# A change to a kernel

A Trainium2 kernel in Tile for eight cores. Each change is traced through the code before it is run; then its result is given, and at the end why.

## The inputs

From the reference program:

~~~python
kernel_name = 'mk_xattn_seq_d2_seqx_r4_41b850'
~~~

The reference program's inputs, by name, type and shape, before any split over the cores:

~~~text
x: bfloat16 [8, 512, 256]
ctx_1024: bfloat16 [8, 1024, 256]
L0_xattn_W_qkv: bfloat16 [768, 256]
L0_xattn_b_qkv: bfloat16 [768]
L0_xattn_W_o: bfloat16 [256, 256]
L0_xattn_b_o: bfloat16 [256]
L0_xattn_ln_gamma: bfloat16 [256]
L0_xattn_ln_beta: bfloat16 [256]
L1_xattn_Wq: bfloat16 [256, 256]
L1_xattn_bq: bfloat16 [256]
L1_xattn_Wk: bfloat16 [256, 256]
L1_xattn_bk: bfloat16 [256]
L1_xattn_Wv: bfloat16 [256, 256]
L1_xattn_bv: bfloat16 [256]
L1_xattn_Wo: bfloat16 [256, 256]
L1_xattn_bo: bfloat16 [256]
L1_xattn_ln_gamma: bfloat16 [256]
L1_xattn_ln_beta: bfloat16 [256]
~~~

## The kernel

This version passes the check below.

~~~python
import concourse.bass as bass
from concourse import mybir
BF = mybir.dt.bfloat16
F32 = mybir.dt.float32
I32 = mybir.dt.int32
ALU = mybir.AluOpType
ACTF = mybir.ActivationFunctionType
AX = mybir.AxisListType
ET = mybir.EngineType
ALL8 = ("core_a", "core_b", "hbm")
GROUPS = [list(range(8))]
def input_shard_spec():
    return {"x": (ALL8, None, None), "ctx_1024": (ALL8, None, None)}
def kernel(tc, ins, outs):
    from contextlib import ExitStack
    import struct
    nc = tc.nc
    P = 128
    NQT, NKT, QB = 4, 8, 256
    two_ones = struct.unpack("<f", struct.pack("<I", 0x3F803F80))[0]
    V, A, G, T, S = nc.vector, nc.scalar, nc.gpsimd, nc.tensor, nc.sync
    with ExitStack() as es:
        const = es.enter_context(tc.tile_pool(name="const", bufs=1))
        work = es.enter_context(tc.tile_pool(name="work", bufs=2))
        pp = es.enter_context(tc.tile_pool(name="pp", bufs=7))
        es.enter_context(tc.manual_schedule(engines={ET.PE, ET.Activation, ET.DVE, ET.SP}))
        ct = lambda shape, dt, name: const.tile(shape, dt, name=name)
        wt = lambda shape, dt, name: work.tile(shape, dt, name=name, tag=name)
        wqkv = [ct([P, 2, 256], BF, f"wqkv{i}") for i in range(3)]
        wsrc = ins["L0_xattn_W_qkv"][:, :].rearrange("(t p) c -> p t c", p=P)
        ctx = [ct([P, 4, 256], BF, f"ctx{i}") for i in range(2)]
        csrc = ins["ctx_1024"][0, :, :].rearrange("(p t) c -> p t c", p=P)
        xs = [ct([P, 2, 256], BF, f"xs{i}") for i in range(2)]
        xsrc = ins["x"][0, :, :].rearrange("(p t) c -> p t c", p=P)
        bqkv = ins["L0_xattn_b_qkv"]
        csplit = lambda ap: ap.rearrange("(c p) -> c p", p=P)
        brow0 = ct([6, P], BF, "brow0")
        S.dma_start(out=ctx[0][:], in_=csrc[:, 0:4, :])
        A.dma_start(out=wqkv[1][:], in_=wsrc[:, 2:4, :])
        S.dma_start(out=xs[0][:], in_=xsrc[:, 0:2, :])
        A.dma_start(out=wqkv[0][:], in_=wsrc[:, 0:2, :])
        S.dma_start(out=brow0[:], in_=csplit(bqkv[:]))
        A.dma_start(out=ctx[1][:], in_=csrc[:, 4:8, :])
        S.dma_start(out=wqkv[2][:], in_=wsrc[:, 4:6, :])
        A.preload_act_table_set("natural_log_exp_and_others")
        S.dma_start(out=xs[1][:], in_=xsrc[:, 2:4, :])
        u32 = lambda ap: ap.bitcast(F32)
        ident = ct([P, P], BF, "ident")
        G.memset(u32(ident[:]), two_ones)
        G.affine_select(out=ident[:], in_=ident[:], compare_op=ALU.is_equal, fill=0.0, base=0,
                        pattern=[[-1, P]], channel_multiplier=1)
        wqT = [ct([P, 2, 2, 2, 4, 2, 16], BF, f"wqT{l}") for l in range(2)]
        V.memset(u32(wqT[0][:].rearrange("p c a e j f d -> p (c a e j f d)")), 0.0)
        vaug = [[ct([P, 2, 16, 32], BF, f"vaug{l}_{k}") for k in range(NKT // 2)] for l in range(2)]
        for k in range(NKT // 2):
            G.memset(u32(vaug[0][k][:].rearrange("p k h e -> p (k h) e"))[:, :, 8:16], two_ones)
        brow1 = ct([10, P], BF, "brow1")
        for k, n in enumerate(("bq", "bk", "ln_gamma", "ln_beta", "bv")):
            G.dma_start(out=brow1[2 * k:2 * k + 2, :], in_=csplit(ins["L1_xattn_" + n][:]))
        wo = [ct([P, 2, 256], BF, f"wo{l}") for l in range(2)]
        S.dma_start(out=wo[0][:], in_=ins["L0_xattn_W_o"][:, :].rearrange("(t p) c -> p t c", p=P))
        w1 = {"Wo": wo[1]}
        for n in ("Wk", "Wv", "Wq"):
            w1[n] = ct([P, 2, 256], BF, "w1" + n)
        for n in ("Wk", "Wv", "Wq", "Wo"):
            S.dma_start(out=w1[n][:], in_=ins["L1_xattn_" + n][:, :].rearrange("(t p) c -> p t c", p=P))
        bc = {}
        for n, key in (("bo0", "L0_xattn_b_o"), ("g0", "L0_xattn_ln_gamma"), ("b0", "L0_xattn_ln_beta"), ("bo1", "L1_xattn_bo")):
            bc[n] = ct([P, 256], BF, "bc_" + n)
            S.dma_start(out=bc[n][:], in_=ins[key][:].partition_broadcast(P))
        ones = ct([P, P], F32, "ones")
        G.memset(ones[:], 1.0)
        G.memset(u32(wqT[1][:].rearrange("p c a e j f d -> p (c a e j f d)")), 0.0)
        wop = [ct([P, 2, 4, 4, 32], BF, f"wop{l}") for l in range(2)]
        for l in range(2):
            G.memset(u32(wop[l][:].rearrange("p o g j e -> p (o g j e)")), 0.0)
        for k in range(NKT // 2):
            G.memset(u32(vaug[1][k][:].rearrange("p k h e -> p (k h) e"))[:, :, 8:16], two_ones)
        bT0 = ct([P, 6], F32, "bT0")
        bT1 = ct([P, 10], F32, "bT1")
        qb = [ct([P, 2, 2], F32, f"qb{l}") for l in range(2)]
        emask = ct([P, 2], F32, "emask")
        def bias_cols(l, alloc=None):
            src, n, dst = ((brow0, 6, bT0), (brow1, 10, bT1))[l]
            ps = (alloc or mtile)(n, BF)
            T.transpose(ps[:], src[:], ident[0:n, 0:n])
            V.tensor_copy(dst[:], ps[:])
            V.tensor_tensor(qb[l][:], dst[:, 0:2].unsqueeze(2).to_broadcast([P, 2, 2]),
                            emask[:].unsqueeze(1).to_broadcast([P, 2, 2]), ALU.mult)
        def copy(out, in_, eng):
            A.copy(out, in_) if eng is A else eng.tensor_copy(out, in_)
        ctxT = [ct([P, 2, 512], BF, f"ctxT{i}") for i in range(2)]
        xT = [ct([P, 2, QB], BF, f"xT{i}") for i in range(2)]
        kT = [[ct([P, 1024], BF, f"kT{l}_{a}") for a in range(2)] for l in range(2)]
        qT = [[[ct([P, 2, QB], BF, f"qT{l}_{b}_{a}") for a in range(2)] for b in range(2)] for l in range(2)]
        turn, main = [0], {}
        def on(bank, n, dt):
            return (bank if dt == F32 else bank.bitcast(dt))[:, 0:n]
        def mtile(n, dt):
            turn[0] ^= 1
            return on(main["misc"][turn[0]][:], n, dt)
        def bank(ap):
            return lambda n, dt: on(ap, n, dt)
        def t_ctx(i, c, eng, alloc=mtile):
            ps = alloc(512, BF)
            for k in range(4):
                T.transpose(ps[:, k * P:(k + 1) * P], ctx[i][:, k, c * P:(c + 1) * P], ident[:])
            copy(ctxT[i][:, c, :], ps[:], eng)
        def t_x(i, eng, alloc=mtile):
            ps = alloc(512, BF)
            for c in range(2):
                for k in range(2):
                    T.transpose(ps[:, (2 * c + k) * P:(2 * c + k + 1) * P], xs[i][:, k, c * P:(c + 1) * P], ident[:])
            copy(xT[i][:].rearrange("p c q -> p (c q)"), ps[:], eng)
        def t_w(src, dst, eng, alloc=mtile):
            ps = alloc(512, BF)
            for c in range(2):
                for o in range(2):
                    T.transpose(ps[:, (2 * c + o) * P:(2 * c + o + 1) * P], src[:, o, c * P:(c + 1) * P], ident[:])
            copy(dst[:].rearrange("p c o -> p (c o)"), ps[:], eng)
        def t_wq(src, dst, engs, halves=(0, 1), alloc=mtile):
            n = len(halves)
            ps = alloc(256 * n, BF)
            for c in range(2):
                for k, o in enumerate(halves):
                    T.transpose(ps[:, (n * c + k) * P:(n * c + k + 1) * P], src[:, o, c * P:(c + 1) * P], ident[:])
            v = ps[:].rearrange("p (c n j e d) -> p c n j e d", c=2, n=n, j=4, e=2)
            for e in range(2):
                for k, o in enumerate(halves):
                    copy(dst[:, :, o, e, :, e, :], v[:, :, k, :, e, :], engs[e])
        def t_wh(src, dst, o, eng, alloc=mtile):
            ps = alloc(256, BF)
            for c in range(2):
                T.transpose(ps[:, c * P:(c + 1) * P], src[:, o, c * P:(c + 1) * P], ident[:])
            copy(dst[:, :, o * P:(o + 1) * P], ps[:].rearrange("p (c o) -> p c o", c=2), eng)
        def evac(out, ps, scale, b, eng):
            if eng is A:
                A.activation(out, ps, ACTF.Identity, bias=b, scale=(1.0 if scale is None else scale))
            elif scale is None:
                V.tensor_scalar(out, ps, b, None, ALU.add)
            else:
                V.tensor_scalar(out, ps, scale, b, ALU.mult, ALU.add)
        def proj_k(l, a, lo, n, w, scale, eng, alloc=mtile):
            ps = alloc(n, F32)
            h, r = lo // 512, lo % 512
            for c in range(2):
                T.matmul(ps[:], w[:, c, a * P:(a + 1) * P], ctxT[h][:, c, r:r + n], start=(c == 0), stop=(c == 1))
            evac(kT[l][a][:, lo:lo + n], ps[:], scale, (bT0, bT1)[l][:, 2 + a:3 + a], eng)
        def q_mm(l, a, e, srcT, ps):
            for c in range(2):
                T.matmul(ps, wqT[l][:, c, a, e].rearrange("p j f d -> p (j f d)"), srcT[:, c, :], start=(c == 0), stop=(c == 1))
        def proj_q1(l, b, a, e, srcT, scale, eng, alloc=mtile):
            ps = alloc(QB, F32)
            q_mm(l, a, e, srcT, ps[:])
            evac(qT[l][b][a][:, e, :], ps[:], scale, qb[l][:, a, e:e + 1], eng)
        def proj_q(l, b, a, srcT, scale, alloc=mtile):
            ps = alloc(2 * QB, F32)
            for e in range(2):
                q_mm(l, a, e, srcT, ps[:, e * QB:(e + 1) * QB])
            v = ps[:].rearrange("p (e q) -> p e q", e=2)
            bias = qb[l][:, a, :].unsqueeze(2).to_broadcast([P, 2, QB])
            if scale is None:
                V.tensor_tensor(qT[l][b][a][:], v, bias, ALU.add)
            else:
                V.scalar_tensor_tensor(qT[l][b][a][:], v, scale, bias, ALU.mult, ALU.add)
        def proj_v(l, kp, w, scale, eng, alloc=mtile):
            ps = alloc(512, F32)
            for kk in range(2):
                kt = 2 * kp + kk
                for c in range(2):
                    T.matmul(ps[:, kk * 256:(kk + 1) * 256], ctxT[kt // 4][:, c, (kt % 4) * P:(kt % 4 + 1) * P], w[:, c, :], start=(c == 0), stop=(c == 1))
            o = vaug[l][kp][:, :, :, 0:16]
            v = ps[:].rearrange("p (k h d) -> p k h d", k=2, d=16)
            if scale is None:
                copy(o, v, eng)
            else:
                V.tensor_scalar(o, v, scale, None, ALU.mult)
        plain = [(g, kp) for g in range(4) for kp in range(4)]
        first = [(g, kp) for h in range(2) for g in range(2) for kp in (2 * h, 2 * h + 1)] + plain[8:]
        short = [(g, kp) for g in range(4) for kp in range(2)]
        blocks = {(0, 0): (0, 256, first), (0, 1): (256, 256, plain), (1, 0): (0, 256, plain), (1, 1): (256, 128, short), (1, 2): (384, 128, short)}
        units = [(l, b, g, kp, j) for (l, b), (_, _, order) in blocks.items() for g, kp in order for j in range(4)]
        pvord = list(range(0, 8)) + list(range(16, 24)) + list(range(8, 16)) + list(range(24, len(units)))
        steps, p0 = [], 0
        while p0 < len(units):
            n = min(2 if len(steps) % 2 else 3, len(units) - p0)
            steps.append(list(range(p0, p0 + n)))
            p0 += n
        onT, where = {}, {}
        def scores(s):
            st = main["st2"] if s % 2 else main["st3"]
            for kk in range(4):
                for i, u in enumerate(steps[s]):
                    l, b, g, kp, j = units[u]
                    q0, nq, _ = blocks[(l, b)]
                    if kk * nq < 512:
                        kt = kp * (512 // nq) + kk
                        T.matmul(st[:, i, kk * nq:(kk + 1) * nq], kT[l][g // 2][32 * j:32 * j + 32, kt * P:(kt + 1) * P],
                                 qT[l][q0 // QB][g // 2][32 * j:32 * j + 32, g % 2, q0 % QB:q0 % QB + nq], start=True, stop=True)
        def expo(s):
            n = len(steps[s])
            st = main["st2"] if s % 2 else main["st3"]
            pt = pp.tile([P, n, 512], BF, name=f"pt{s % 2}", tag=f"pt{s % 2}")
            A.activation(pt[:], st[:, 0:n], ACTF.Exp, scale=0.25)
            for i, u in enumerate(steps[s]):
                where[u] = (pt, i)
        def norm(l, b, g):
            n = blocks[(l, b)][1]
            a = main["acc"][:, 0:n]
            t1 = wt([P, n // 32, 32], F32, f"t1_{n}")
            V.transpose(t1[:].rearrange("p b e -> p (b e)"), a)
            rec = wt([P, n // 32, 1], F32, f"rec_{n}")
            V.reciprocal(rec[:], t1[:, :, 16:17])
            t2 = wt([P, n // 32, 32], BF, f"t2_{n}")
            V.tensor_tensor(t2[:], t1[:], rec[:].to_broadcast([P, n // 32, 32]), ALU.mult)
            V.transpose(onT[(l, b)][:, g, :], t2[:].rearrange("p b e -> p (b e)"))
        def pv(us):
            l, b, g = units[us[0]][:3]
            n = blocks[(l, b)][1]
            if (l, b) not in onT:
                onT[(l, b)] = ct([P, 4, n], BF, f"onT{l}_{b}")
            w = 512 // n
            for kk in range(w):
                for u in us:
                    kp, j = units[u][3:]
                    pt, i = where[u]
                    h = (g // 2) * 8 + 2 * j + g % 2
                    kt = kp * w + kk
                    T.matmul(main["acc"][32 * j:32 * j + 32, 0:n], vaug[l][kt // 2][:, kt % 2, h, :], pt[:, i, kk * n:(kk + 1) * n],
                             start=(kt == 0), stop=(kt == NKT - 1))
            if (kp + 1) * w == NKT and j == 3:
                norm(l, b, g)
        def out_proj(o, w, t, alloc=mtile):
            ps = alloc(256, F32)
            for g in range(4):
                T.matmul(ps[:], o[:, g, t * P:(t + 1) * P], w[:, g, :], start=(g == 0), stop=(g == 3))
            return ps
        woT = [ct([P, 4, 256], BF, f"woT{l}") for l in range(2)]
        woTp = [ct([P, 2, 256], BF, f"woTp{l}") for l in range(2)]
        bof = [ct([P, 256], F32, f"bof{l}") for l in range(2)]
        def wo_pad(l, src):
            for o in range(2):
                for a in range(2):
                    G.tensor_copy(wop[l][:, o, 2 * a:2 * a + 2, :, 0:16].rearrange("p e j d -> p j e d"),
                                  src[:, o, a * P:(a + 1) * P].rearrange("p (j e d) -> p j e d", e=2, d=16))
        def t_wo(l, eng):
            ps = mtile(1024, BF)
            for g in range(4):
                for o in range(2):
                    T.transpose(ps[:, (2 * g + o) * P:(2 * g + o + 1) * P], wop[l][:, o, g].rearrange("p j e -> p (j e)"), ident[:])
            copy(woT[l][:].rearrange("p g o -> p (g o)"), ps[:], eng)
        bvl = [ct([P, 2, P], BF, f"bvl{l}") for l in range(2)]
        def bv_lhs(l):
            for c in range(2):
                V.tensor_copy(bvl[l][:, c, :], (bT0[:, 4 + c:5 + c], bT1[:, 8 + c:9 + c])[l].to_broadcast([P, P]))
        def bo_fold(l, scale, bcast):
            ps = mtile(256, F32)
            for c in range(2):
                T.matmul(ps[:], bvl[l][:, c, :], woTp[l][:, c, :], start=(c == 0), stop=(c == 1))
            if scale is None:
                V.tensor_tensor(bof[l][:], ps[:], bcast[:], ALU.add)
            else:
                V.scalar_tensor_tensor(bof[l][:], ps[:], scale, bcast[:], ALU.mult, ALU.add)
        xb0 = [ct([P, 2, 256], F32, f"xb0_{b}") for b in range(2)]
        xb1 = [ct([P, 2, 256], F32, f"xb1_{b}") for b in range(2)]
        gam, tern = {}, {}
        QN = ("Wk", "Wv", "Wq", "Wo")
        part, gm = ct([P, 4], F32, "part"), ct([P, 4], F32, "gm")
        thr = ct([P, 2, 4], F32, "thr")
        def quant_sum(i):
            V.tensor_reduce(part[:, i:i + 1], w1[QN[i]][:].rearrange("p t c -> p (t c)"), AX.X, ALU.add, apply_absolute_value=True)
        def quant_thr():
            ps = mtile(4, F32)
            T.matmul(ps[:], ones[:], part[:], start=True, stop=True)
            V.tensor_scalar(gm[:], ps[:], 1.0 / 65536, None, ALU.mult)
            V.tensor_scalar(thr[:, 0, :], gm[:], 1e-5, 0.5, ALU.add, ALU.mult)
            V.tensor_scalar(thr[:, 1, :], gm[:], 1e-5, -0.5, ALU.add, ALU.mult)
            for i, n in enumerate(QN):
                gam[n] = gm[:, i:i + 1]
        def quant(i):
            n = QN[i]
            lt = wt([P, 2, 256], BF, "lt")
            V.tensor_scalar(lt[:], w1[n][:], thr[:, 1, i:i + 1], None, ALU.is_lt)
            tr = ct([P, 2, 256], BF, "tern" + n)
            fl = lambda t: t[:].rearrange("p t c -> p (t c)")
            V.scalar_tensor_tensor(fl(tr), fl(w1[n]), thr[:, 0, i:i + 1], fl(lt), ALU.is_gt, ALU.subtract)
            tern[n] = tr
        mhalf = ct([P, 2, 1], F32, "mhalf")
        G.memset(mhalf[:], -0.5)
        def rstd(var, name):
            v, r = wt([P, 2, 1], F32, name + "v"), wt([P, 2, 1], F32, name)
            G.tensor_scalar(v[:], var, 1e-5, None, ALU.add)
            G.tensor_tensor(r[:], v[:], mhalf[:], ALU.pow)
            return r
        mid = {}
        def mid0(b, tt):
            if tt == 0:
                mid[b] = wt([P, 2, 256], F32, "z"), wt([P, 2, 2], F32, "mv")
            z, mv = mid[b]
            ps = out_proj(onT[(0, b)], woT[0], tt)
            V.tensor_tensor(z[:, tt, :], ps[:], xb0[b][:, tt, :], ALU.add)
            st = wt([P, 6], F32, "st6")
            V.bn_stats(st[:], z[:, tt, :])
            V.bn_aggr(mv[:, tt, :], st[:])
        def mid1(b):
            z, mv = mid[b]
            r0 = rstd(mv[:, :, 1:2], "r0")
            mid[b] = z, mv, r0, wt([P, 2, 256], F32, "x1"), wt([P, 2, 2], F32, "mv1")
        def mid1x(b, tt):
            z, mv, r0, x1, mv1 = mid[b]
            V.tensor_scalar(x1[:, tt, :], z[:, tt, :], mv[:, tt, 0:1], r0[:, tt, :], ALU.subtract, ALU.mult)
            G.tensor_tensor(x1[:, tt, :], x1[:, tt, :], bc["g0"][:], ALU.mult)
            G.tensor_tensor(x1[:, tt, :], x1[:, tt, :], bc["b0"][:], ALU.add)
        def mid1s(b, tt):
            z, mv, r0, x1, mv1 = mid[b]
            st = wt([P, 6], F32, "st7")
            V.bn_stats(st[:], x1[:, tt, :])
            V.bn_aggr(mv1[:, tt, :], st[:])
            G.tensor_tensor(xb1[b][:, tt, :], x1[:, tt, :], bof[1][:], ALU.add)
        def mid1n(b):
            z, mv, r0, x1, mv1 = mid[b]
            r1 = rstd(mv1[:, :, 1:2], "r1")
            xn = wt([P, 2, 256], BF, "xn")
            for tt in range(2):
                V.tensor_scalar(xn[:, tt, :], x1[:, tt, :], mv1[:, tt, 0:1], r1[:, tt, :], ALU.subtract, ALU.mult)
            mid[b] = xn
        def mid2(b):
            xn = mid[b]
            xnT = wt([P, 2, QB], BF, "xnT")
            ps = mtile(2 * QB, BF)
            for c in range(2):
                for tt in range(2):
                    T.transpose(ps[:, (2 * c + tt) * P:(2 * c + tt + 1) * P], xn[:, tt, c * P:(c + 1) * P], ident[:])
            for c in range(2):
                V.tensor_scalar(xnT[:, c, :], ps[:, c * QB:(c + 1) * QB], bT1[:, 4 + c:5 + c], bT1[:, 6 + c:7 + c], ALU.mult, ALU.add)
            mid[b] = xnT
        outv = outs[0][:, :, :].rearrange("r (p t) c -> p r t c", p=P)
        def finish(b):
            q0, n, _ = blocks[(1, b)]
            nt, t0 = n // P, q0 // P
            y = ct([P, nt * 256], BF, f"y{b}")
            for tt in range(nt):
                ps = out_proj(onT[(1, b)], woT[1], tt)
                V.scalar_tensor_tensor(y[:, tt * 256:(tt + 1) * 256], ps[:], gam["Wo"], xb1[q0 // QB][:, (t0 + tt) % 2, :], ALU.mult, ALU.add)
            every = ct([P, 8, nt * 256], BF, f"every{b}")
            with tc.collective(replica_groups=GROUPS, shared_outs=[every[:]], sems=1) as cc:
                (recv,) = cc.sems
                cc.remote_dma_broadcast_einops(every[:], y[:], remote_sem=recv, repeat="R p f -> S p R f")
                cc.wait_inc(recv, 16, acquire=[every[:]])
            for r0 in range(0, 8, 4):
                S.dma_start(out=outv[:, r0:r0 + 4, t0:t0 + nt, :],
                            in_=every[:, r0:r0 + 4, :].rearrange("p r (t c) -> p r t c", c=256))
        wkT = [ct([P, 2, 256], BF, f"wkT{l}") for l in range(2)]
        wvT = [ct([P, 2, 256], BF, f"wvT{l}") for l in range(2)]
        V.tensor_reduce(emask[:], ident[:].rearrange("p (j e d) -> p e j d", j=4, e=2), AX.XY, ALU.add)
        with tc.tile_pool(name="pro", bufs=1, space=bass.MemoryType.PSUM) as pro:
            pb = [pro.tile([P, 512], F32, name=f"pb{i}") for i in range(8)]
            on_ = lambda i: bank(pb[i][:])
            t_ctx(0, 0, V, on_(0))
            t_ctx(0, 1, A, on_(1))
            t_wh(wqkv[1], wkT[0], 0, V, on_(6))
            t_x(0, A, on_(2))
            t_wq(wqkv[0], wqT[0], [V, V], (0,), on_(7))
            bias_cols(0, on_(5))
            proj_k(0, 0, 0, 256, wkT[0], None, V, on_(3))
            proj_q1(0, 0, 0, 0, xT[0], None, A, on_(4))
            proj_k(0, 0, 256, 256, wkT[0], None, A, on_(6))
            proj_q1(0, 0, 0, 1, xT[0], None, V, on_(7))
            t_wh(wqkv[1], wkT[0], 1, V, on_(5))
        psum = es.enter_context(tc.tile_pool(name="psum", bufs=1, space=bass.MemoryType.PSUM, reuse_waits="tile"))
        main["st3"] = psum.tile([P, 3, 512], F32, name="st3")
        main["st2"] = psum.tile([P, 2, 512], F32, name="st2")
        main["acc"] = psum.tile([P, 512], F32, name="accb")
        main["misc"] = [psum.tile([P, 512], F32, name=f"misc{i}") for i in range(2)]
        scores(0)
        scores(1)
        t_wq(wqkv[0], wqT[0], [V, V], (1,))
        F = lambda f, *a: (lambda: f(*a))
        v0 = lambda kp: F(proj_v, 0, kp, wvT[0], None, V)
        k0 = lambda a, h: F(proj_k, 0, a, 512 * h, 512, wkT[0], None, V)
        q0 = lambda b, a: F(proj_q, 0, b, a, xT[b], None)
        k1 = lambda a, h: (lambda: proj_k(1, a, 512 * h, 512, wkT[1], gam["Wk"], V))
        v1 = lambda kp: (lambda: proj_v(1, kp, wvT[1], gam["Wv"], V))
        q1 = lambda b, a: (lambda: proj_q(1, b, a, mid[b], gam["Wq"]))
        pvq = []
        for i in range(0, len(pvord), 5):
            for u in pvord[i:i + 5]:
                if pvq and pvq[-1][0] == i and units[pvq[-1][1][0]][:3] == units[u][:3]:
                    pvq[-1][1].append(u)
                else:
                    pvq.append((i, [u]))
        behind = [False]
        def pv_next():
            i, us = pvq[0]
            if all(u in where for u in us):
                pvq.pop(0)
                pv(us)
                behind[0] = bool(pvq) and pvq[0][0] == i
        def xb():
            bo_fold(0, None, bc["bo0"])
            for t in range(NQT):
                G.tensor_tensor(xb0[t // 2][:, t % 2, :], xs[t // 2][:, t % 2, :], bof[0][:], ALU.add)
        wo_pad(0, wo[0])
        bg = {
            0: [F(t_ctx, 1, 0, V), F(t_ctx, 1, 1, V)],
            1: [k0(0, 1)],
            2: [F(t_w, wqkv[2], wvT[0], V)],
            3: [v0(0)],
            4: [v0(1)],
            5: [pv_next, v0(2)],
            6: [v0(3)],
            7: [pv_next, k0(1, 0)],
            8: [q0(0, 1)],
            9: [pv_next, k0(1, 1)],
            10: [pv_next],
            11: [pv_next, F(t_x, 1, V)],
            12: [pv_next, q0(1, 0)],
        }
        def at(m, *fs):
            bg.setdefault(m, []).extend(fs)
        def sums(*ks):
            for k in ks:
                quant_sum(k)
        for s in range(13, 110, 2):
            at(s, pv_next)
        def bo1():
            t_w(tern["Wo"], woTp[1], V)
            bo_fold(1, gam["Wo"][:], bc["bo1"])
        tw = lambda n, dst: (lambda: t_w(tern[n], dst, V))
        for k, fs in enumerate([
            [F(bias_cols, 1), F(bv_lhs, 0)], [q0(1, 1), F(sums, 0)], [F(t_w, wo[0], woTp[0], V), F(sums, 1)], [F(t_wo, 0, V)], [F(sums, 2, 3), F(bv_lhs, 1)], [xb],
            [quant_thr], [F(quant, 0)], [F(quant, 1)], [tw("Wk", wkT[1]), F(quant, 3), lambda: wo_pad(1, tern["Wo"])], [tw("Wv", wvT[1])], [F(quant, 2)], [k1(0, 0)],
            [lambda: t_w(tern["Wo"], woTp[1], V)], [F(mid0, 0, 0)], [F(mid0, 0, 1), F(mid1, 0)], [lambda: t_wq(tern["Wq"], wqT[1], [V, V])],
            [lambda: bo_fold(1, gam["Wo"], bc["bo1"]), F(mid1x, 0, 0)], [F(mid1x, 0, 1), k1(0, 1)], [v1(0)], [F(mid1s, 0, 0), F(mid1s, 0, 1)], [v1(1)], [F(mid1n, 0)], [v1(2)], [F(mid2, 0)], [F(t_wo, 1, V)],
            [q1(0, 0)], [v1(3)], [k1(1, 0)], [k1(1, 1)], [q1(0, 1)]]):
            at(13 + k, *fs)
        at(54, F(mid0, 1, 0))
        at(55, F(mid0, 1, 1), F(mid1, 1))
        at(57, F(mid1x, 1, 0), F(mid1x, 1, 1))
        at(60, F(mid1s, 1, 0), F(mid1s, 1, 1))
        at(63, F(mid1n, 1))
        at(66, F(mid2, 1))
        at(68, q1(1, 0))
        at(70, q1(1, 1))
        at(80, F(finish, 0))
        at(93, F(finish, 1))
        ns = len(steps)
        for s in range(ns):
            expo(s)
            if s + 2 < ns:
                scores(s + 2)
            if behind[0]:
                pv_next()
            for f in bg.get(s, []):
                f()
        while pvq:
            pv_next()
        finish(2)
~~~

## The check

Each version is built for the chip and then run in the instruction-level simulator with its race detector on. The run must end, and the outputs must be finite and agree with the reference within bounds. A version can fail by a data race, a semaphore race, a deadlock, NaN or inf, wrong values, a read of memory that it has not written, or a refusal by the build. The simulator fills memory that was never written with NaN and refuses most reads of bytes that still belong to an earlier tile. Tile gives a tile its slot at its first write; tiles of one tag take their slots in the order in which the code first writes them, while other ready work may be reordered; a deadlock over slots is found when the kernel is built.

## Change 1, to the kernel above

~~~diff
--- before.py
+++ after.py
@@ -316,9 +316,10 @@
             st = wt([P, 6], F32, "st7")
             V.bn_stats(st[:], x1[:, tt, :])
             V.bn_aggr(mv1[:, tt, :], st[:])
-            G.tensor_tensor(xb1[b][:, tt, :], x1[:, tt, :], bof[1][:], ALU.add)
         def mid1n(b):
             z, mv, r0, x1, mv1 = mid[b]
+            for tt in range(2):
+                G.tensor_tensor(xb1[b][:, tt, :], x1[:, tt, :], bof[1][:], ALU.add)
             r1 = rstd(mv1[:, :, 1:2], "r1")
             xn = wt([P, 2, 256], BF, "xn")
             for tt in range(2):
@@ -382,74 +383,84 @@
         k1 = lambda a, h: (lambda: proj_k(1, a, 512 * h, 512, wkT[1], gam["Wk"], V))
         v1 = lambda kp: (lambda: proj_v(1, kp, wvT[1], gam["Wv"], V))
         q1 = lambda b, a: (lambda: proj_q(1, b, a, mid[b], gam["Wq"]))
-        pvq = []
-        for i in range(0, len(pvord), 5):
-            for u in pvord[i:i + 5]:
-                if pvq and pvq[-1][0] == i and units[pvq[-1][1][0]][:3] == units[u][:3]:
-                    pvq[-1][1].append(u)
-                else:
-                    pvq.append((i, [u]))
-        behind = [False]
+        pvq = [pvord[i:i + 4] for i in range(0, len(pvord), 4)]
         def pv_next():
-            i, us = pvq[0]
-            if all(u in where for u in us):
-                pvq.pop(0)
-                pv(us)
-                behind[0] = bool(pvq) and pvq[0][0] == i
+            if pvq and all(u in where for u in pvq[0]):
+                pv(pvq.pop(0))
+        def backlog():
+            n = 0
+            while n < len(pvq) and all(u in where for u in pvq[n]):
+                n += 1
+            return n
         def xb():
             bo_fold(0, None, bc["bo0"])
             for t in range(NQT):
                 G.tensor_tensor(xb0[t // 2][:, t % 2, :], xs[t // 2][:, t % 2, :], bof[0][:], ALU.add)
         wo_pad(0, wo[0])
-        bg = {
-            0: [F(t_ctx, 1, 0, V), F(t_ctx, 1, 1, V)],
-            1: [k0(0, 1)],
-            2: [F(t_w, wqkv[2], wvT[0], V)],
-            3: [v0(0)],
-            4: [v0(1)],
-            5: [pv_next, v0(2)],
-            6: [v0(3)],
-            7: [pv_next, k0(1, 0)],
-            8: [q0(0, 1)],
-            9: [pv_next, k0(1, 1)],
-            10: [pv_next],
-            11: [pv_next, F(t_x, 1, V)],
-            12: [pv_next, q0(1, 0)],
-        }
+        bg = {}
         def at(m, *fs):
             bg.setdefault(m, []).extend(fs)
         def sums(*ks):
             for k in ks:
                 quant_sum(k)
-        for s in range(13, 110, 2):
-            at(s, pv_next)
         def bo1():
             t_w(tern["Wo"], woTp[1], V)
             bo_fold(1, gam["Wo"][:], bc["bo1"])
         tw = lambda n, dst: (lambda: t_w(tern[n], dst, V))
-        for k, fs in enumerate([
-            [F(bias_cols, 1), F(bv_lhs, 0)], [q0(1, 1), F(sums, 0)], [F(t_w, wo[0], woTp[0], V), F(sums, 1)], [F(t_wo, 0, V)], [F(sums, 2, 3), F(bv_lhs, 1)], [xb],
-            [quant_thr], [F(quant, 0)], [F(quant, 1)], [tw("Wk", wkT[1]), F(quant, 3), lambda: wo_pad(1, tern["Wo"])], [tw("Wv", wvT[1])], [F(quant, 2)], [k1(0, 0)],
-            [lambda: t_w(tern["Wo"], woTp[1], V)], [F(mid0, 0, 0)], [F(mid0, 0, 1), F(mid1, 0)], [lambda: t_wq(tern["Wq"], wqT[1], [V, V])],
-            [lambda: bo_fold(1, gam["Wo"], bc["bo1"]), F(mid1x, 0, 0)], [F(mid1x, 0, 1), k1(0, 1)], [v1(0)], [F(mid1s, 0, 0), F(mid1s, 0, 1)], [v1(1)], [F(mid1n, 0)], [v1(2)], [F(mid2, 0)], [F(t_wo, 1, V)],
-            [q1(0, 0)], [v1(3)], [k1(1, 0)], [k1(1, 1)], [q1(0, 1)]]):
-            at(13 + k, *fs)
+        at(0, F(t_ctx, 1, 0, V), F(t_ctx, 1, 1, V))
+        at(1, k0(0, 1))
+        at(2, F(t_w, wqkv[2], wvT[0], V))
+        at(3, v0(0))
+        at(4, v0(1))
+        at(5, k0(1, 0))
+        at(6, v0(2))
+        at(7, q0(0, 1))
+        at(8, v0(3))
+        at(11, k0(1, 1))
+        at(13, F(t_x, 1, V), F(bias_cols, 1), F(bv_lhs, 0))
+        at(15, q0(1, 0))
+        at(17, q0(1, 1))
+        at(19, F(t_w, wo[0], woTp[0], V), F(sums, 0))
+        at(21, F(t_wo, 0, V), F(sums, 1))
+        at(23, xb, F(sums, 2, 3), F(bv_lhs, 1))
+        at(25, quant_thr, F(quant, 0))
+        at(27, F(mid0, 0, 0))
+        at(29, F(mid0, 0, 1), F(mid1, 0))
+        at(30, F(quant, 1))
+        at(31, tw("Wk", wkT[1]), F(mid1x, 0, 0))
+        at(32, F(quant, 3), lambda: wo_pad(1, tern["Wo"]))
+        at(33, tw("Wv", wvT[1]), F(mid1x, 0, 1))
+        at(34, F(quant, 2))
+        at(35, k1(0, 0))
+        at(37, tw("Wo", woTp[1]), F(mid1s, 0, 0), F(mid1s, 0, 1))
+        at(39, lambda: bo_fold(1, gam["Wo"], bc["bo1"]), F(mid1n, 0))
+        at(41, lambda: t_wq(tern["Wq"], wqT[1], [V, V]), F(mid2, 0))
+        at(43, q1(0, 0))
+        at(45, k1(0, 1))
+        at(47, v1(0))
+        at(49, v1(1))
+        at(51, v1(2))
+        at(53, v1(3))
         at(54, F(mid0, 1, 0))
         at(55, F(mid0, 1, 1), F(mid1, 1))
-        at(57, F(mid1x, 1, 0), F(mid1x, 1, 1))
-        at(60, F(mid1s, 1, 0), F(mid1s, 1, 1))
+        at(57, k1(1, 0), F(mid1x, 1, 0), F(mid1x, 1, 1))
+        at(59, q1(0, 1))
+        at(61, k1(1, 1), F(mid1s, 1, 0), F(mid1s, 1, 1))
         at(63, F(mid1n, 1))
-        at(66, F(mid2, 1))
-        at(68, q1(1, 0))
-        at(70, q1(1, 1))
-        at(80, F(finish, 0))
+        at(65, F(t_wo, 1, V))
+        at(67, F(mid2, 1))
+        at(69, q1(1, 0))
+        at(71, q1(1, 1))
+        at(81, F(finish, 0))
         at(93, F(finish, 1))
         ns = len(steps)
         for s in range(ns):
             expo(s)
             if s + 2 < ns:
                 scores(s + 2)
-            if behind[0]:
+            if s >= 6 and s % 2 == 0:
+                pv_next()
+            if s >= 6 and backlog() >= 2:
                 pv_next()
             for f in bg.get(s, []):
                 f()
~~~

### Trace

**1. The hunks.**
- `mid1s`/`mid1n`: the gpsimd add that writes `xb1[b]` from `x1` and `bof[1]` moves from `mid1s` to the top of `mid1n`, in a loop over both `tt`.
- `pvq`: groups of five split by (l,b,g), with a `behind` flag, become plain slices of four from `pvord`. `backlog()` counts the leading ready groups. This touches `main["acc"]`, tags `pt0`/`pt1`, `vaug` and `onT`.
- `bg`: all background work gets new step numbers. This touches the `misc` banks and `kT`, `qT`, `vaug`, `tern`, `mid`, `bof`.
- Loop: one `pv_next` at even s ≥ 6, and a second call whenever `backlog() >= 2`.

No pool, shape, DMA or collective changes.

**2. The `xb1` move.** Is `bof[1]` written before `G.tensor_tensor(xb1[b][:, tt, :], x1[:, tt, :], bof[1][:], ALU.add)`? For b=0, `mid1n` stands at 39 behind `bo_fold(1, ...)` in the same list, so the write is traced first. For b=1 it runs at 63. `mid1s` at 37 no longer touches `bof[1]`. The `x1` tag has two buffers and two tiles, so neither is recycled. The operands are SBUF F32 on gpsimd, which is legal. In order.

**3. Group contents.** Blocks hold 64, 64, 64, 32 and 32 units, 256 in all. Steps take 3 and 2 units, so step 2m starts at unit 5m and there are 103 steps, 0 to 102. Every (g,kp) has four units j=0..3, and the `pvord` swaps move multiples of eight. Hence each slice of four is exactly one (l,b,g,kp), 64 groups in all. `kp`, `j` after the loop in `pv` belong to the last unit, j=3, so `if (kp + 1) * w == NKT and j == 3:` fires norm once per g. The order is g0 kp0..3 (q0–q3), g1 (q4–q7), and so on: `acc` never holds two g at once. In each 32-row quadrant the first write is the kt=0 start; the Trainium skill's PSUM page makes the clear per bank and quadrant, so the four j groups do not clear one another.

**4. When each group is issued.** After `expo(s)`, 5m+3 units exist for s=2m and 5m+5 for s=2m+1.
- s=6 (18 units): q0. q2 needs unit 19, so the backlog is 1.
- s=7 (20): q1 and q2 ready, q1 issued.
- s=8 (23): q2; q3 needs unit 23, absent.
- s=9 (25): q3, q4, q5 ready, q3 issued.
- s=10 (28): q4, then q5, since q5 and q6 were ready.
- s=12: q6. s=14: q7. s=15 (40 units, q8 and q9 ready): q8. s=16: q9.
- From here eight steps issue five groups: q10 at 18, q11 at 20, q12 at 22, q13 at 23, q14 at 24, q15 at 26.
- So ten are done after 16, 15 after 24, 30 after 48, 45 after 72, 60 after 96; q60 at 98, q61 at 100, q62 at 102.
- `while pvq` issues q63; all its units are in `where`, so the loop ends.

**5. Does PV read `vaug` before it is written?** q0 (kp0) at 6 against `v0(0)` at 3; q1 at 7 against `v0(1)` at 4. q2 at 8 against `v0(2)` in the background of step 6. q3 at 9 against `v0(3)` in the background of step 8: one step of margin, and had q3 been ready at 8 it would have come too early, but unit 23 is made by step 9. Layer 1: q32 cannot start before 54 (30 done after 48, q30 at 50, q31 at 52), and `v1(0..3)` are at 47 to 53.

**6. Can the `pt` slots deadlock?** Seven buffers per tag mean step s has a free slot once the tiles up to s−14 have been read. If all seven slots of the tag were still held for PVs traced after `scores(s+2)`, PE would wait for `expo(s)`, which waits for PE. Step 14 needs units 0–2, read by q0 at 6. For step 17, step 3 (units 8, 9) is read by q4 at 10. For step 20, step 6 (15–17) is read by q5 at 10 and q2 at 8. In steady state the lag is about two steps, far under 14. No cycle.

**7. Scores against their inputs.** `scores(s+2)` is traced at s, ahead of the background of s.
- Unit 16 (kp2, step 6, issued at 4): `k0(0,1)` at 1.
- Unit 32 (g2, step 12, issued at 10): `k0(1,0)` at 5, `q0(0,1)` at 7.
- Unit 40 (step 16, issued at 14): `k0(1,1)` at 11.
- Unit 64 (step 25, issued at 23): `t_x(1)` at 13, `q0(1,0)` at 15. Unit 96 comes later; `q0(1,1)` at 17.
- Unit 128 (step 51, issued at 49): `k1(0,0)` at 35, `q1(0,0)` at 43. Unit 136 (step 54, at 52): `k1(0,1)` at 45.
- Unit 160 (step 64, at 62): `k1(1,0)` at 57, `q1(0,1)` at 59. Unit 168 (step 67, at 65): `k1(1,1)` at 61.
- Unit 192 (step 76, at 74): `q1(1,0)` at 69, `q1(1,1)` at 71.

Every write comes first.

**8. Readers of `onT`.** `mid0(0,0)` at 27 needs the norm of q15, issued at 26: one step early. `mid0(1,0)` at 54 needs q31, issued at 52. `finish(0)` at 81 needs q47: 45 done after 72, then 74, 76, 78, so q47 is at 78. `finish(1)` at 93 needs q55: 50 after 80, then 82, 84, 86, 87, 88, 90, so q55 is at 90. `finish(2)` follows the drain.

**9. The quantisation and fold chain.** Sums 19, 21, 23; `quant_thr` 25, which also fills `gam`; `quant` 0 at 25, 1 at 30, 3 at 32, 2 at 34. Uses: `tern["Wk"]` 31, `tern["Wo"]` 32 after its quant in the same list, `tern["Wv"]` 33, `woTp[1]` 37, `bo_fold(1)` 39, `tern["Wq"]` 41. The lookups sit in lambdas, so no early KeyError. `bias_cols(1)` at 13 precedes `bv_lhs(1)` at 23. `xb` at 23 follows `woTp[0]` at 19 and `bv_lhs(0)` at 13; `woT[0]` at 21 and `woT[1]` at 65 precede 27 and 81.

**10. The mid chain and `mid[b]` states.** b=0: 27, 29, 31, 33, 37, 39, 41, with q1 at 43 and 59 while `mid[0]` is still `xnT`. b=1: 54, 55, 57, 61, 63, 67, 69, 71. `xnT` has two slots for two tiles, and `lt` is read inside each `quant`, so recycled slots wait only on earlier work. `mtile` users copy out before the next turn of that bank; tile tracking orders them.

**11. Weighing.** The program order on PE, ACT and DVE only points backwards, and gpsimd work depends on earlier instructions. The riskiest new accesses are `mid0(0,0)` at 27, closed by q15 at 26, and q3 at 9, closed by `at(8, v0(3))`. No fault was found; the forecast is that the version passes.

Verdict before the run: it passes the check (chance of passing: 93 in 100).

### Result

The version passed the check.

## Why change 1 passed

A near version read memory that it had not written, or went out of bounds:

~~~text
concourse.bass_interp.WorkerFailure: Worker process crashed during simulation: 1 (exit code 1), 2 (exit code 1), 3 (exit code 1), 4 (exit code 1), 5 (exit code 1), 6 (exit code 1), 7 (exit code 1), 8 (exit code 1)
Worker 1 raised RuntimeError: Attempt to read data for sbuf tensor vaug0_3_131 (id: 20) accessed memory that's partially uninitialized
(The other workers' errors are in this exception's `raised`, and on stderr.)
~~~

From that version to this one:

~~~diff
--- before.py
+++ after.py
@@ -416,5 +416,5 @@
         at(6, v0(2))
         at(7, q0(0, 1))
-        at(9, v0(3))
+        at(8, v0(3))
         at(11, k0(1, 1))
         at(13, F(t_x, 1, V), F(bias_cols, 1), F(bv_lhs, 0))
~~~

The deciding spot is the first PV group with `kp` 3. `pvord` puts units 20 to 23 fourth, and unit 23 exists only after `expo(9)`: 23 units are done at step 8 and 25 at step 9. At step 9 three groups are ready, so `backlog() >= 2` calls `pv_next`, which reads `vaug[0][3]`.

`pv_next` is traced ahead of `for f in bg.get(s, [])`. A background job of step 9 therefore comes after that read, while `at(8, v0(3))` comes before it. Tile can only order a read behind a write already traced.

The near version differs solely in `at(9, v0(3))`. There the matmul reads `vaug0_3` when only the memset of `[:, :, 8:16]` in the 4-byte view has been traced; `proj_v` has not yet written elements 0:16. That matches "partially uninitialized" on `vaug0_3_131`. The message does not name the reading instruction, but the `pv` matmul is the only instruction in the code that reads `vaug`.

The rule, from the code's program order and the message: the `proj_v` filling `vaug[0][kp]` must be traced in an earlier step than the first PV of that `kp`. The other three hold too: `v0(0)` at 3 and `v0(1)` at 4 precede groups at 6 and 7, and `v0(2)` at 6 precedes the group at 8.

On a chip. No chip run of this version is shown, and a pass in the simulator leaves that open.

The trace in hindsight. The forecast was right. Step 5 decided it: it set q3 at 9 against `v0(3)` at 8 and saw "one step of margin", which is the line the near version moved. Two slips stand in step 1. "all background work gets new step numbers" is too broad: `v0(0)` at 3, `v0(1)` at 4, `mid0` for b=1 at 54 and 55 and `finish(1)` at 93, among others, keep theirs; no later step rests on it. And "a second call whenever `backlog() >= 2`" leaves out the guard `s >= 6`; at step 5, 15 units already make q0 and q1 ready. Step 4 starts at 6, so its counts are unaffected and recount correctly. The result settles the doubt over `vaug` order in the simulator, and also the slot question of step 6.

To carry over. When a software-pipelined loop is re-timed, find the first step at which each consumer becomes ready and check that its producer is traced before it, counting whether background jobs of a step come before or after the consumer in the loop body.
